# A change to a kernel

A Trainium2 kernel in raw Bass. Each change is traced through the code before it is run; then its result is given, and at the end why.

## The inputs

From the reference program:

~~~python
kernel_name = 'mk_flamingo_gated_d4_seqx_r4_f0add8'
~~~

The reference program's inputs, by name, type and shape:

~~~text
x: float32 [8, 256, 256]
ctx_768: float32 [8, 77, 192]
mask_BxS_bf1: bool [8, 256]
mask_BxS2_bf1: bool [8, 77]
g_xattn: float32 [4]
g_ffn: float32 [4]
L0_xattn_Wq: float32 [256, 128]
L0_xattn_Wk: float32 [192, 128]
L0_xattn_Wv: float32 [192, 256]
L0_xattn_W_film_in: float32 [256, 512]
L0_xattn_b_film_in: float32 [512]
L0_xattn_W_film_out: float32 [256, 512]
L0_xattn_b_film_out: float32 [512]
L0_xattn_g_norm_in: float32 [256]
L0_xattn_b_norm_in: float32 [256]
L0_xattn_g_norm_out: float32 [256]
L0_xattn_b_norm_out: float32 [256]
L0_xattn_g_ffn: float32 [256]
L0_xattn_b_ffn: float32 [256]
L0_xattn_W1: float32 [256, 1024]
L0_xattn_b1: float32 [1024]
L0_xattn_W2: float32 [1024, 256]
L0_xattn_b2: float32 [256]
L0_xattn_log_dt: float32 [256]
L0_xattn_A_re: float32 [256, 64]
L0_xattn_A_im: float32 [256, 64]
L0_xattn_C_re: float32 [256, 64]
L0_xattn_C_im: float32 [256, 64]
L0_xattn_D_skip: float32 [256]
L0_xattn_mod_gate: float32 []
L0_ffn_w_router: float32 [256, 8]
L0_ffn_w1: float32 [8, 256, 1024]
L0_ffn_b1: float32 [8, 1024]
L0_ffn_w2: float32 [8, 1024, 256]
L0_ffn_b2: float32 [8, 256]
L1_xattn_w_q: float32 [256, 1024]
L1_xattn_w_k: float32 [192, 1024]
L1_xattn_w_v: float32 [192, 1024]
L1_xattn_w_out: float32 [1024, 256]
L1_xattn_b_out: float32 [256]
L1_ffn_W1: float32 [8, 256, 1024]
L1_ffn_b1: float32 [8, 1024]
L1_ffn_W2: float32 [8, 1024, 256]
L1_ffn_b2: float32 [8, 256]
L1_ffn_Wr: float32 [256, 8]
L1_ffn_br: float32 [8]
L2_xattn_Wq: float32 [256, 1024]
L2_xattn_Wk: float32 [192, 1024]
L2_xattn_Wv: float32 [192, 1024]
L2_xattn_Wout: float32 [1024, 256]
L2_xattn_bout: float32 [256]
L2_ffn_router_w: float32 [8, 256]
L2_ffn_gate_w: float32 [8, 704, 256]
L2_ffn_up_w: float32 [8, 704, 256]
L2_ffn_down_w: float32 [8, 256, 704]
L3_xattn_Wq: float32 [256, 512]
L3_xattn_Wk: float32 [192, 512]
L3_xattn_Wv: float32 [192, 512]
L3_xattn_Wo: float32 [512, 256]
L3_xattn_bo: float32 [256]
L3_ffn_Wg: float32 [16, 256]
L3_ffn_We_gate: float32 [16, 128, 256]
L3_ffn_We_up: float32 [16, 128, 256]
L3_ffn_We_down: float32 [16, 256, 128]
L3_ffn_Ws_gate: float32 [512, 256]
L3_ffn_Ws_up: float32 [512, 256]
L3_ffn_Ws_down: float32 [256, 512]
L3_ffn_Wsg: float32 [1, 256]
~~~

## The kernel

This version passes the check below. Parts that the changes do not touch are left out, as marked.

~~~python
import math
from contextlib import ExitStack
import concourse.bass as bass
from concourse import mybir
F32 = mybir.dt.float32
F16 = mybir.dt.float16
U32 = mybir.dt.uint32
U8 = mybir.dt.uint8
ALU = mybir.AluOpType
ACT = mybir.ActivationFunctionType
X = mybir.AxisListType.X
P = 128
B, S, D = 8, 256, 256
NT = B * S // P
# ... lines 15 to 17 left out
GA = B * G
# ... lines 19 to 24 left out
NS4, LAGS = 64, S
# ... lines 26 to 28 left out
CAPACITY = int(1.5 * B * S * 2 / 8)
# ... lines 30 to 44 left out
def build(nc, a, out):
    ctx = ExitStack()
    with ctx:
# ... lines 48 to 52 left out
        xT = sb("xT", [P, 2, KD, B * S], F16)
# ... lines 54 to 89 left out
        xnd = nc.dram_tensor("normed_rows", [B * S, D], F32, kind="Internal").ap()
        xacc = nc.dram_tensor("residual_rows", [B * S + TROWS, D], F32, kind="Internal").ap()
# ... lines 92 to 136 left out
        prog = {"pe": [], "act": [], "dve": []}
# ... lines 138 to 158 left out
        class Norm:
# ... lines 160 to 164 left out
            def __init__(self, name, src, keep=None, affine=None, reloads=0, route=None):
                self.src, self.keep, self.affine, self.reloads, self.route = src, keep, affine, reloads, route
# ... lines 167 to 204 left out
            def dve_tiles(self):
                if self.keep is not None:
                    self.dve_kept(0)
                    with dve.Fori(0, NT // 4 - 1) as i:
# ... lines 209 to 213 left out
                with dve.Fori(0, NT // 4) as i:
# ... lines 215 to 228 left out
            def pe_tiles(self):
                if self.keep is not None:
                    for t in range(NT):
                        self.pe_tile(t, t % 4, self.keep[:, t, :])
                        if self.route and t >= 4:
                            self.route.logits(t - 4, self)
                    if self.route:
                        for t in range(NT - 4, NT):
                            self.route.logits(t, self)
                    return
                with pe.Fori(0, NT // 4) as i:
                    for k in range(4):
                        self.pe_tile(4 * i + k, k, xn[:, k])
            def act_tiles(self):
                with act.Fori(0, NT // 4) as i:
# ... lines 244 to 249 left out
        def norm_stage(n, stage):
# ... lines 251 to 254 left out
            prog["pe"] += [n.pe_tiles]
            if n.route is None:
                prog["dve"].append(lambda: barrier(dve, 2, stage))
                prog["act"].append(lambda: barrier(act, 1, stage))
                prog["pe"].append(lambda: barrier(pe, 0, stage))
        ROUTE_END = 3072
        ROUTE3_END = 4608
        WORK = ROUTE_END
        WSLOT = WORK + 5120
        ONEHOT = WSLOT + 8704
        route_sems = [sem("route_" + n) for n in ("logits_ready", "exp_arg_ready", "exp_ready", "chosen_ready",
                                                  "positions_ready", "tiles_ready", "one_hots_ready",
                                                  "tokens_ready", "lists_ready", "slots_ready",
                                                  "weights_ready", "weights_listed", "rows_ready")]
        class Route:
            def __init__(self, name, layer):
                self.layer = layer
                self.col, self.E = ROUTERS[layer]
                self.full, self.arg, self.ex, self.sel, self.pos, self.s_te, self.s_oh, self.s_tk, self.s_ls, self.s_ix, \
                    self.s_wr, self.s_wl, self.s_row = route_sems
                ne = self.ne = 16 if layer == 3 else 8
                self.rows_, self.nt_, self.cols_ = (P, 2 * STEPS3, 2 * STEPS3) if layer == 3 else (TROWS, NTILE, GATHERS)
                ntile, cols = self.nt_, self.cols_
                ar = Area()
                self.L = ar.f32(NT, 17)
                self.mx = ar.f32(NT, 8)
                self.ix = ar.f32(NT, 8)
                self.ixf = ar.f32(NT, 2)
                self.e = ar.f32(NT, 17)
                self.s = ar.f32(NT, 16)
                self.t = ar.f32(NT, 16)
                self.h = ar.f16(NT, 16)
                self.den = ar.f32(NT)
                self.oh = ar.f32(NT, 2, ne)
                self.pr = ar.f32(NT, 2, ne)
                self.pos2 = ar.f32(NT, ne)
                self.slot = ar.f32(NT, 2)
                self.thi = ar.f32(NT, 2)
                self.tlo = ar.f32(NT, 2)
                self.w2 = ar.f32(NT, 2)
                self.wh = ar.f16(2, NT, 2) if layer < 3 else None
                self.row = ar.f32(cols)
                self.pad = ar.f32(cols)
                self.to = ar.f32(cols).bitcast(U32) if layer < 3 else None
                self.from_ = ar.f32(NT, 2).bitcast(U32) if layer == 3 else None
                self.wsl = ar.f32(cols) if layer < 3 else None
                self.nt, self.base, self.cum = (ar.f32(ne) for _ in range(3))
                self.c88 = ar.f32(ne, ne)
                self.cmp = ar.f32(ntile, ne)
                self.tef, self.tel = ar.f32(ntile + 1), ar.f32(ntile + 1)
                self.te = ar.f32(ntile + 1).bitcast(U32)
                self.ids = ar.f32(cols).bitcast(U32)
                self.less = less[:] if layer < 3 else ar.f32(16, 16)
                assert ar.at <= (ROUTE3_END if layer == 3 else ROUTE_END), ar.at
                onehot = Area(ONEHOT)
                self.oh_lo = onehot.f16(2 * NT, P)
                self.oh_hi = onehot.f16(2 * NT, cols)
                self.oh_tok = onehot.f16(2 * NT, cols)
                self.end = onehot.at
            def tiles(self):
                layer, den, ne, rows_, ntile, cols = self.layer, self.den, self.ne, self.rows_, self.nt_, self.cols_
                total = ps[:, 5, NT * ne:NT * ne + ne]
                dve.tensor_scalar(self.nt, total, 1.0 / rows_, (rows_ - 1.0) / rows_ - 0.5 + 0.5 / rows_, ALU.mult, ALU.add)
                if layer == 1:
                    dve.tensor_reduce(den[:, 1:2], total, X, ALU.add)
# ... lines 320 to 326 stand in the diff
                    dve.tensor_copy(fits[:, 1:2], den[0:1, 2:3])
                dve.drain()
                dve.tensor_tensor(self.c88, bcast(self.nt, ne), self.less, ALU.mult)
                dve.drain()
                dve.tensor_reduce(self.base, self.c88, X, ALU.add)
                dve.drain()
                pos = ps[:, 5, 0:NT * ne].rearrange("p (t e) -> p t e", t=NT)
                dve.tensor_tensor(self.cum, self.base, self.nt, ALU.add)
                dve.scalar_tensor_tensor(self.pos2, bcast(self.base, NT), float(rows_), pos, ALU.mult, ALU.add)
                dve.drain()
                nth = iota16[0:1, 0:ntile].unsqueeze(2).to_broadcast([1, ntile, ne])
                dve.tensor_tensor(self.cmp[0:1], bcast(self.cum[0:1], ntile), nth, ALU.is_le)
                dve.tensor_tensor(self.pr, self.oh, self.pos2.unsqueeze(2).to_broadcast([P, NT, 2, ne]), ALU.mult)
                dve.drain()
                tef, tel = self.tef[0:1, 0:ntile], self.tel[0:1, 0:ntile]
                dve.tensor_reduce(tef, self.cmp[0:1], X, ALU.add)
                dve.tensor_reduce(self.slot, self.pr, X, ALU.add)
                dve.drain()
                dve.tensor_scalar(tef, tef, ne - 1.0, None, ALU.min)
                dve.tensor_scalar(self.thi, self.slot, 1.0 / P, 0.5 / P - 0.5, ALU.mult, ALU.add)
                dve.drain()
                if layer == 1:
                    dve.tensor_scalar(tel, iota16[0:1, 0:NTILE], 7.0, None, ALU.min)
                    dve.drain()
                    dve.tensor_tensor(tef, tef, tel, ALU.subtract)
                    dve.drain()
                    dve.tensor_scalar(tef, tef, den[0:1, 2:3], None, ALU.mult)
                    dve.drain()
                    dve.tensor_tensor(tef, tef, tel, ALU.add)
                    dve.drain()
                dve.tensor_copy(self.te[0:1, 0:ntile], tef)
                dve.tensor_scalar(self.thi, self.thi, ROUND, None, ALU.add)
                dve.drain().then_inc(self.s_te, 1)
                dve.tensor_scalar(self.thi, self.thi, ROUND, None, ALU.subtract)
                dve.drain()
                dve.scalar_tensor_tensor(self.tlo, self.thi, -float(P), self.slot, ALU.mult, ALU.add)
                dve.drain()
                for c in range(4):
                    n = slice(8 * c, 8 * c + 8)
                    hi, lo = (v[:, 4 * c:4 * c + 4, :].rearrange("p t k -> p (t k)").unsqueeze(2)
                              for v in (self.thi, self.tlo))
                    dve.tensor_tensor(self.oh_hi[:, n, :], bcast(iota16[:, 0:cols], 8),
                                      hi.to_broadcast([P, 8, cols]), ALU.is_equal)
                    dve.tensor_tensor(self.oh_lo[:, n, :], bcast(iota16[:], 8), lo.to_broadcast([P, 8, P]), ALU.is_equal)
                    dve.drain().then_inc(self.s_oh, 1)
            def lists(self):
                ne, cols = self.ne, self.cols_
                ids, w = ps[:, 6, 0:cols], wgt[:, :, 0:ne].unsqueeze(2).to_broadcast([P, NT, 2, ne])
                dve.tensor_tensor(self.oh, self.oh, w, ALU.mult)
                dve.drain()
                dve.tensor_reduce(self.w2, self.oh, X, ALU.add)
                dve.drain()
                dve.wait_ge(self.s_ls, self.layer + 1)
                dve.tensor_scalar(self.row, ids, 1.0, 0.0, ALU.subtract, ALU.max)
                dve.tensor_scalar(self.pad, ids, 0.0, None, ALU.is_equal)
                dve.drain()
                dve.tensor_copy(self.ids, self.row)
                if self.layer == 3:
                    dve.tensor_copy(self.from_, self.slot)
                dve.drain().then_inc(self.s_ix, 1)
                spare_rows = cst[:, C_TOK + NT:C_TOK + NT + 2]
                if self.layer == 3:
                    return
                dve.tensor_scalar(self.w2, self.w2, 1024.0, None, ALU.mult)
                pad = self.pad.rearrange("p (t q) -> p t q", q=2)
                dve.tensor_tensor(pad, pad, bcast(spare_rows, NTILE), ALU.mult)
# ... lines 393 to 402 left out
            def dve_slot_weights(self):
                dve.wait_ge(self.s_wl, self.layer + 1)
                dve.tensor_scalar(self.wsl, ps[:, 5, 0:GATHERS], 1.0 / 1024.0, None, ALU.mult)
                dve.drain().then_inc(self.s_row, 1)
# ... lines 407 to 413 left out
            def pe_part(self):
                ne, cols = self.ne, self.cols_
                pe.wait_ge(self.sel, self.layer + 1)
                pe.matmul(ps[:, 5, 0:NT * ne], tri[:], self.h[:, :, 0:ne], start=True, stop=True)
                for t in range(NT - 1):
                    rest = NT - 1 - t
                    src = self.h[:, t:t + 1, 0:ne].to_broadcast([P, rest, ne])
                    m = pe.matmul(ps[:, 5, (t + 1) * ne:NT * ne], ones[:], src, start=False,
                                  stop=True, skip_group_check=True)
                for t in range(NT):
                    m = pe.matmul(ps[:, 5, NT * ne:NT * ne + ne], ones[:], self.h[:, t, 0:ne], start=t == 0,
                                  stop=t == NT - 1)
                m.then_inc(self.pos, 1)
                for n in range(2 * NT):
                    if n % 8 == 0:
                        pe.wait_ge(self.s_tk, 4 * self.layer + n // 8 + 1)
                    m = pe.matmul(ps[:, 6, 0:cols], self.oh_lo[:, n, :], self.oh_tok[:, n, :], start=n == 0,
                                  stop=n == 2 * NT - 1)
                m.then_inc(self.s_ls, 1)
            def pe_slot_weights(self):
                pe.wait_ge(self.s_wr, self.layer + 1)
                for n in range(2 * NT):
                    for h, weighted in enumerate((self.oh_tok, self.oh_hi)):
                        m = pe.matmul(ps[:, 5, 0:GATHERS], self.oh_lo[:, n, :], weighted[:, n, :],
                                      start=n == 0 and h == 0, stop=n == 2 * NT - 1 and h == 1)
                m.then_inc(self.s_wl, 1)
# ... lines 440 to 449 left out
            def dve_part(self):
# ... lines 451 to 486 left out
                if layer == 3:
                    dve.tensor_tensor(self.less, bcast(iota, 16), iota.unsqueeze(2).to_broadcast([P, 16, 16]), ALU.is_lt)
                dve.drain()
                dve.wait_ge(self.ex, layer + 1)
                den = self.den[:]
                if layer == 2:
                    dve.tensor_reduce(den, e[:, :, 0:ne], X, ALU.add)
# ... lines 494 to 496 left out
                if layer != 2:
                    dve.tensor_reduce(den, s, X, ALU.add)
                    dve.drain()
                dve.reciprocal(den, den)
                dve.drain()
                dve.tensor_scalar(den, den, tg[:, 4 + layer:5 + layer], INV, ALU.mult, ALU.mult)
                dve.drain()
                dve.tensor_tensor(wgt[:, :, 0:ne], s, den.unsqueeze(2).to_broadcast([P, NT, ne]), ALU.mult)
# ... lines 505 to 512 left out
                if layer == 0:
                    dve.tensor_scalar(t2, ps[:, 5, 0:NT * 8].rearrange("p (t e) -> p t e", t=NT), float(CAPACITY), None, ALU.is_lt)
# ... lines 515 to 521 left out
        NCH = B * S // TOK
        Q = TOK // P
        class Ffn:
# ... lines 525 to 582 left out
            def pe_part(self):
# ... lines 584 to 633 left out
                self.schedule(pe.Fori, unit_up, unit_down, begin, end)
# ... lines 635 to 638 left out
            def act_part(self):
# ... lines 640 to 654 left out
                self.schedule(act.Fori, unit_up, nothing, nothing, nothing)
            def dve_part(self):
                def unit_up(i0, off, c, j):
                    n = self.unit(i0, off, c, j)
                    m, r, bk = self.cols[j], j % self.R, self.bank(j)
                    hf = ps[0:m, bk + 1 if self.gated else bk, :]
                    if self.gated:
                        dve.wait_ge(self.s_act, n + 1 + self.R)
                        dve.scalar_tensor_tensor(hf, hf, INV, self.hf[0:m, r, :], ALU.mult, ALU.mult)\
                            .then_inc(self.s_upfree, 1)
                    dve.wait_ge(self.s_hhi, n + 1)
                    dve.tensor_tensor(self.hh[0:m, r, 1, :], hf, self.hh[0:m, r, 0, :], ALU.subtract)\
                        .then_inc(self.s_h, 1)
                def unit_down(i0, off, c, j):
                    if not (self.each or j == self.nh - 1):
                        return
                    n = self.unit(i0, off, c, j)
                    dve.drain()
                    dve.wait_ge(self.s_hfree, n + 1 + self.R)
                    for q in range(Q):
                        t = c * Q + q
                        if self.each:
                            y = ps[:, 4 + 2 * (j % 2) + q // 2, (q % 2) * D:(q % 2 + 1) * D]
                        else:
                            y = ps[:, 4 + q, 0:D]
                        i = dve.scalar_tensor_tensor(self.dst[:, t, :], y, self.weight(t, i0 + off, j),
                                                     self.dst[:, t, :], ALU.mult, ALU.add)
                    i.then_inc(self.s_yfree, 1)
                self.schedule(dve.Fori, unit_up, unit_down, nothing, nothing)
        class Sorted:
            R, CR, LAG = 4, 4, 3
            def __init__(self, name, cols, act_fn, gated, route, before=None):
                self.name, self.cols, self.fn, self.gated = name, cols, act_fn, gated
                self.route, self.norm, self.layer = route, route.norm, route.layer
# ... lines 689 to 753 left out
            def walk(self, fori, eng):
                NH = self.NH
                def body(i, k, last):
                    nxt = (i, 1) if k == 0 else (i + 1, 0)
                    for j in range(NH):
                        nx = j + self.LAG
                        if nx < NH:
                            eng.up(i, k, nx)
                        elif not last:
                            eng.up(*nxt, nx - NH)
                        eng.down(i, k, j)
                        if j == self.turn_at and not last:
                            eng.turn(*nxt)
                eng.turn(0, 0)
                for j in range(self.LAG):
                    eng.up(0, 0, j)
                eng.slot_weights()
                with fori(0, NTILE // 2) as i:
                    body(i, 0, False)
                    body(i, 1, False)
                body(NTILE // 2, 0, True)
# ... lines 775 to 777 left out
            def sp_part(self, sp, hook):
                sp.wait_ge(s_end[2], self.norm.stage)
                sp.dma_start(xacc[0:B * S].rearrange("(t p) d -> p t d", p=P), x[:]).then_inc(s_xac, 16)
                if self.layer == 0:
                    sp.dma_start(xacc[B * S:B * S + TROWS].rearrange("(t p) d -> p t d", p=P), x[:, 0:2, :]).then_inc(s_xac, 16)
# ... lines 783 to 788 left out
                sp.wait_ge(self.route.s_te, self.layer + 1)
                n1, n2 = self.n1 // 2, self.n2 // 2
                for t in range(NTILE):
                    k = t % 2
                    e = sp.value_load(self.route.te[0:1, t:t + 1], min_val=0, max_val=7)
# ... lines 794 to 803 left out
        class SortedPE:
            def __init__(self, F):
                self.F, self.slot_weights = F, F.route.pe_slot_weights
# ... lines 807 to 866 left out
        class SortedDVE:
            def __init__(self, F):
                self.F, self.slot_weights = F, F.route.dve_slot_weights
            def turn(self, i, k):
                F = self.F
                dve.wait_ge(F.s_th, F.tile(i, k) + 1)
                dve.tensor_tensor(F.xe[:, k, 1, :], ps[:, 6 + k, :], F.xe[:, k, 0, :], ALU.subtract).then_inc(F.s_tl, 1)
            def up(self, i, k, j):
                F = self.F
                n, m, r = F.unit(i, k, j), F.cols[j], F.part(k, j)
                hf = F.up_out(k, j, 1 if F.gated else 0)
                if F.gated:
                    dve.wait_ge(F.s_act, n + 1)
                    dve.scalar_tensor_tensor(hf, hf, INV, F.hf[0:m, r, :], ALU.mult, ALU.mult).then_inc(F.s_upfree, 1)
                dve.wait_ge(F.s_hhi, n + 1)
                dve.tensor_tensor(F.hh[0:m, r, 1, :], hf, F.hh[0:m, r, 0, :], ALU.subtract).then_inc(F.s_h, 1)
            def down(self, i, k, j):
                F = self.F
                if j == F.NH - 1:
                    dve.wait_ge(F.s_hfree, F.unit(i, k, j) + 1)
                    dve.wait_ge(F.s_yf, F.tile(i, k) + 1)
                    for q in range(2):
                        m = dve.tensor_scalar(F.ysb[:, k, q * D:(q + 1) * D], ps[:, 4 + k, q * D:(q + 1) * D],
                                              F.route.wsl[:, bass.ds(4 * i + (2 * k + q), 1)], None, ALU.mult)
                    m.then_inc(F.s_y, 1)
        class SortedPool:
            def __init__(self, F, pool):
                self.F, self.pool = F, pool
            def run(self, hook):
                F, pool = self.F, self.pool
                pool.wait_ge(F.route.s_ix, F.layer + 1)
# ... lines 898 to 905 left out
            def rows(self, hook):
                F, pool = self.F, self.pool
                for t in range(NTILE):
                    if t >= 2:
                        pool.wait_ge(F.s_tf, F.tiles + t - 1)
                    for q in range(2):
                        n = 2 * t + q
                        pool.indirect_dma_start(F.xin[:, t % 2, q, :], None, xnd,
                                                bass.IndirectOffsetOnAxis(ap=F.route.ids[:, n:n + 1], axis=0))\
# ... lines 915 to 921 left out
            def add(self, t):
# ... lines 923 to 925 left out
                if t == 0:
                    pool.wait_ge(F.route.s_row, F.layer + 1)
# ... lines 928 to 931 left out
                for q in range(2):
                    n = 2 * t + q
                    pool.indirect_dma_start(xacc, bass.IndirectOffsetOnAxis(ap=F.route.to[:, n:n + 1], axis=0),
# ... lines 935 to 940 left out
        class Sparse:
            def __init__(self, route, prev):
                self.route, self.norm = route, route.norm
# ... lines 944 to 960 left out
            def sp_part(self, sp):
# ... lines 962 to 967 left out
                sp.wait_ge(self.route.s_te, 4)
                for t in range(2 * STEPS3):
                    e = sp.value_load(self.route.te[0:1, t:t + 1], min_val=0, max_val=15)
# ... lines 971 to 987 left out
            def pool_part(self, pool):
                pool.wait_ge(self.route.s_ix, 4)
                pool.wait_ge(s_xnd, 64 * 4)
                for t in range(2 * STEPS3):
                    pool.indirect_dma_start(self.xin[:, t, :], None, xnd,
                                            bass.IndirectOffsetOnAxis(ap=self.route.ids[:, t:t + 1], axis=0))\
# ... lines 994 to 996 left out
                for c in range(4):
                    for t in range(4 * c, 4 * c + 4):
                        for j in range(2):
                            pool.indirect_dma_start(self.yv[:, j, t, :], None, ysd,
                                                    bass.IndirectOffsetOnAxis(ap=self.route.from_[:, t, j:j + 1], axis=0))\
# ... lines 1002 to 1006 left out
            def pe_part(self):
                for c in range(2):
                    pe.wait_ge(self.s_in[c], 32 * self.rounds[c] + 16 * STEPS3)
                self.pe_turn(0)
                self.pe_turn(1)
                self.pe_up(0)
                for s_ in range(STEPS3):
                    if s_ + 2 < STEPS3:
                        self.pe_turn(s_ + 2)
                    if s_ + 1 < STEPS3:
                        self.pe_up(s_ + 1)
                    self.pe_down(s_)
# ... lines 1019 to 1077 left out
            def dve_part(self):
                self.dve_turn(0)
                self.dve_turn(1)
                self.dve_up(0)
                for s_ in range(STEPS3):
                    if s_ + 2 < STEPS3:
                        self.dve_turn(s_ + 2)
                    if s_ + 1 < STEPS3:
                        self.dve_up(s_ + 1)
                for c in range(4):
                    dve.wait_ge(self.s_yv(c), 32 * self.rounds[c % 2] + (16 * STEPS3 if c < 2 else 0) + 128)
                    for t in range(4 * c, 4 * c + 4):
                        for j in range(2):
                            m = dve.scalar_tensor_tensor(x[:, t, :], self.yv[:, j, t, :], self.route.w2[:, t, j:j + 1],
                                                         x[:, t, :], ALU.mult, ALU.add)
                            dve.drain()
                    m.then_inc(self.s_h, 1)
# ... lines 1095 to 1107 left out
        class Attn:
            def __init__(self, name, jobq, jobk, inner, dh, layer, merged, before=None):
# ... lines 1110 to 1116 left out
                self.q = ar.f16(2, self.NC, S)
                self.o = ar.f16(2, self.NC, S)
# ... lines 1119 to 1132 left out
                self.pT = ar.f16(2, 2, self.NB, S)
# ... lines 1134 to 1147 left out
                self.tr0 = before.tr0 + 16 * B * before.G if before else 0
# ... lines 1149 to 1151 left out
            def events(self, T):
                G_, last = self.G, B * self.G
# ... lines 1154 to 1164 left out
                if 0 <= T - 3 < last:
                    pb, pg = divmod(T - 3, G_)
                    ev.append(("pvhalf" if self.merged and pg % 2 == 0 else "pv", pb, pg))
                    if not self.merged and pg % 2 == 1 and pb + 1 < B:
                        ev.append(("v", pb + 1, pg // 2))
                if T < last and b + 1 < B and not self.merged:
# ... lines 1171 to 1173 left out
                if T < last and self.merged and g % 2 == 0:
                    if g > 0 and b + 1 < B:
# ... lines 1176 to 1184 left out
            def plan(self):
# ... lines 1186 to 1192 left out
                self.tail = [e for T in range(B * G_, B * G_ + 4) for e in self.events(T)]
                self.tail_act = [e for T in range(B * G_, B * G_ + 4) for e in self.uses_first(T)]
                bodies = [[e for T in range(b * G_, (b + 1) * G_) for e in self.events(T)] for b in range(B)]
                self.bodies_act = [[e for T in range(b * G_, (b + 1) * G_) for e in self.uses_first(T)] for b in range(B)]
                rel = [[(k, b - n, g) for k, b, g in body] for n, body in enumerate(bodies)]
                self.bodies = bodies
                self.h = next(h for h in range(B) if rel[h] == rel[B - 2])
                assert all(r == rel[self.h] for r in rel[self.h:B - 1])
# ... lines 1201 to 1214 left out
            def walk(self, fori, eng):
                on_act = isinstance(eng, AttnACT)
                bodies, tail = (self.bodies_act, self.tail_act) if on_act else (self.bodies, self.tail)
                for e in self.first:
                    eng.event(*e, 0)
                for body in bodies[:self.h]:
                    for e in body:
                        eng.event(*e, 0)
                with fori(0, B - 1 - self.h) as i:
                    for e in bodies[self.h]:
                        eng.event(*e, i)
                for e in bodies[B - 1] + tail:
                    eng.event(*e, 0)
# ... lines 1228 to 1302 left out
            def q_entries(self, i):
                r = []
                for c0 in range(0, self.NC, 2):
                    def fill(bk, c0=c0):
                        for c in range(2):
                            for k in range(KD):
                                m = mm3(ps[:, bk, c * S:(c + 1) * S], lambda h: self.wq(h, k, c0 + c),
                                        lambda h: xT[:, h, k, bass.ds(i * S, S)], k == 0, k == KD - 1)
# ... lines 1311 to 1315 left out
        class AttnPE:
# ... lines 1317 to 1364 left out
            def pv(self, g, bk, k):
                A = self.A
                if A.merged:
                    at = 0 if k == "pvhalf" else S
                    for kc in range(5):
                        rows = A.kc[kc]
                        m = mm3(ps[:, bk, at:at + S], lambda h: A.v[0:rows, h, kc, g * P:(g + 1) * P],
                                lambda h: A.pT[0:rows, g % 2, h, kc, :], kc == 0, kc == 4)
                else:
                    for c in range(2):
                        for b in range(2):
                            hd = 2 * c + b
                            col = (4 * g + hd) * A.dh
                            m = mm3(ps[b * 64:(b + 1) * 64, bk, c * S:(c + 1) * S],
# ... lines 1379 to 1470 left out
        class AttnSP:
            def __init__(self, A, sp):
                self.A, self.sp = A, sp
            def run(self, between):
                A, sp = self.A, self.sp
                for T in range(B * A.G):
# ... lines 1477 to 1494 left out
        def attn_stage(A, stage):
            A.odrain = odrain(A)
            def pe_part():
                for j in sorted({A.jobq, A.jobk}):
                    pe.wait_ge(s_w, j + 1)
                if not A.merged:
                    pe.wait_ge(A.s_z, 1)
                A.walk(pe.Fori, AttnPE(A))
                pe.drain().then_inc(s_wfree, len({A.jobq, A.jobk}))
                barrier(pe, 0, stage)
            def act_part():
                if not A.merged:
                    act.wait_ge(A.s_z, 1)
                A.walk(act.Fori, AttnACT(A))
                barrier(act, 1, stage)
            def dve_part():
                if not A.merged:
                    dve.memset(A.k[:, :, :, :].rearrange("p h c n -> p (h c n)"), 0.0)
                    dve.memset(A.hl[:].rearrange("p r t h (c n) -> p (r t h c) n", n=P)[:, :, G:P], 0.0)
                else:
                    dve.memset(A.hl[:].rearrange("p r t h n -> p (r t h) n")[:, :, GA:5 * P], 0.0)
                dve.tensor_scalar(sm[:, 4, 0:1], tg[:, A.layer:A.layer + 1], INV, None, ALU.mult)
                if A.merged:
                    dve.drain()
                else:
                    dve.drain().then_inc(A.s_z, 1)
                A.walk(dve.Fori, AttnDVE(A))
                barrier(dve, 2, stage)
            prog["pe"].append(pe_part)
            prog["act"].append(act_part)
            prog["dve"].append(dve_part)
# ... lines 1526 to 1529 left out
        class KGen:
# ... lines 1531 to 1567 left out
            def dve_part(self):
# ... lines 1569 to 1667 left out
            def pe_part(self):
                pe.wait_ge(self.s_t, 1)
                for g in range(D // 8):
                    l = self.e2[:, 8 * g:8 * g + 8, :].rearrange("p d a -> p (d a)")
                    r = self.e1[:, 8 * g:8 * g + 8, :].rearrange("p d a -> p (d a)")
                    m = pe.matmul(ps[:, g // 4, (g % 4) * P:(g % 4 + 1) * P], l, r, start=True, stop=True)
                    if g % 4 == 3:
                        m.then_inc(self.s_k, 1)
            def store(self):
# ... lines 1677 to 1680 left out
                for e in range(8):
                    act.dma_start(kdram[:, 127:127 + S, :].rearrange("(g e) (a b) c -> e a g (b c)", e=8, b=16)[e],
# ... lines 1683 to 1691 left out
        tz = L0.f16(TR, TG, S, 2)
# ... lines 1693 to 1696 left out
        class Attn0:
            def __init__(self):
                ar = Area(ystart)
                self.q = ar.f16(2, S)
# ... lines 1701 to 1707 left out
                self.den = ar.f32(2, H0)
                self.am = ar.f32(2, G)
                self.amT = ar.f16(2, S)
                self.mb = ar.f32(B, G)
# ... lines 1712 to 1715 left out
                assert ar.at <= tz0 + TR * TG * S
# ... lines 1717 to 1733 left out
            def walk(self, fori, step):
                step(-1, False, False, True)
                step(0, False, True, True)
                with fori(0, B - 2) as i:
                    step(i + 1, True, True, True)
                step(B - 1, True, True, False)
                step(B, True, False, False)
            def pe_part(self):
                pe.wait_ge(s_w, J_X0 + 1)
                pe.wait_ge(self.s_z, 1)
                self.walk(pe.Fori, self.pe_step)
            def pe_step(self, i, prev, rounds, nxt):
# ... lines 1746 to 1750 left out
                if prev:
# ... lines 1752 to 1754 left out
                    for k in range(KC):
                        m = mm3(ps[0:G, 4, S:S + D], cx(i - 1, k), self.w0(2304 + 256 + k * D, D, CP), k == 0, k == KC - 1)
                if nxt:
                    for k in range(KC):
                        mm3(ps[:, 0, 0:G], self.w0(2304 + k * P, P, CP), cx(i + 1, k), k == 0, k == KC - 1)
                    for k in range(KD):
                        m = mm3(ps[:, 0, P:P + S], self.w0(k * P, P), lambda h: xT[:, h, k, bass.ds((i + 1) * S, S)],
# ... lines 1762 to 1764 left out
                if prev:
                    for c in range(KD):
                        m = mm3(ps[:, 5, c * S:(c + 1) * S], lambda h: self.v[0:G, h, c * P:(c + 1) * P],
# ... lines 1768 to 1774 left out
                if prev:
                    pe.wait_ge(self.s_lo, 3 * q + 2)
                    pe.wait_ge(s_pst, film_steps[0])
                    for t in range(2):
                        for bank, at in ((self.FIN[t], 256), (self.FOUT[t], 1280)):
                            r0 = 2 * D * (at == 1280)
                            pe.matmul(ps[:, bank, :], ones[0:33, :], frow[0:33, r0:r0 + 2 * D], start=True, stop=False)
                            for k in range(KD):
                                m = mm3(ps[:, bank, :], lambda h: xT[:, h, k, bass.ds((i - 1) * S + t * P, P)],
# ... lines 1784 to 1794 left out
            def act_part(self):
                act.wait_ge(self.s_z, 1)
                self.walk(act.Fori, self.act_step)
            def act_step(self, i, prev, rounds, nxt):
                q = i + 1
                act.wait_ge(self.s_f, 3 * q + 1)
                if prev:
                    act.activation(self.amT[0:G, 0, :], ps[0:G, 4, 0:S], ACT.Copy)
                    m = act.activation(self.v[0:G, 0, :], ps[0:G, 4, S:S + D], ACT.Copy, scale=INV)
                if nxt:
                    for o, v in self.kblocks(0):
                        act.activation(o, v, ACT.Copy, scale=INV)
                    m = act.activation(self.q[:, 0, :], ps[:, 0, P:P + S], ACT.Copy, scale=INV)
# ... lines 1808 to 1823 left out
                act.activation(xT[:, 0, :, bass.ds((i - 1) * S, S)], shaped(ps[:, 5, :], (KD, S)), ACT.Copy)\
# ... lines 1825 to 1837 left out
            def dve_part(self):
                dve.tensor_tensor(iota16[:].rearrange("p (a b) -> p a b", b=16),
                                  cst[:, C_K16:C_K16 + 8].unsqueeze(2).to_broadcast([P, 8, 16]),
                                  bcast(iota, 8), ALU.add)
                dve.tensor_tensor(less[:], bcast(iota[:, 0:8], 8), iota[:, 0:8].unsqueeze(2).to_broadcast([P, 8, 8]), ALU.is_lt)
                dve.tensor_scalar(tok1[:], cst[:, C_TOK:C_TOK + NT], 1.0, None, ALU.add)
                dve.wait_ge(s_rows, N_ROWS)
                dve.tensor_copy(self.mb[:].rearrange("p a b -> p (a b)"), mk8[:])
                dve.tensor_copy(tmk[:], tm8[:])
                dve.memset(self.k[:].rearrange("p a b -> p (a b)"), 0.0)
                dve.drain()
                dve.tensor_scalar(self.mb[:], self.mb[:], -NEG, NEG, ALU.mult, ALU.add)
                dve.tensor_scalar(tmk[:], tmk[:], 1.0 / H0, None, ALU.mult)
                dve.scalar_tensor_tensor(sm[:, 5], mean[:], -1.0, rstd[:], ALU.mult, ALU.mult)
                dve.drain().then_inc(self.s_z, 1)
                self.walk(dve.Fori, self.dve_step)
            def dve_step(self, i, prev, rounds, nxt):
# ... lines 1855 to 1863 left out
                if prev:
                    dve.tensor_tensor(self.amT[0:G, 1, :], ps[0:G, 4, 0:S], self.amT[0:G, 0, :], ALU.subtract)
                    m = dve.scalar_tensor_tensor(self.v[0:G, 1, :], ps[0:G, 4, S:S + D], INV, self.v[0:G, 0, :],
                                                 ALU.mult, ALU.subtract)
                if nxt:
                    for (o, v), (oh, _) in zip(self.kblocks(1), self.kblocks(0)):
                        dve.scalar_tensor_tensor(o, v, INV, oh, ALU.mult, ALU.subtract)
                    m = dve.scalar_tensor_tensor(self.q[:, 1, :], ps[:, 0, P:P + S], INV, self.q[:, 0, :],
# ... lines 1872 to 1875 left out
                if prev:
                    dve.wait_ge(self.s_hi, 2 * q + 2)
                    dve.tensor_tensor(xT[:, 1, :, bass.ds((i - 1) * S, S)], shaped(ps[:, 5, :], (KD, S)),
                                      xT[:, 0, :, bass.ds((i - 1) * S, S)], ALU.subtract).then_inc(self.s_lo, 1)
# ... lines 1880 to 1895 left out
                dve.tensor_reduce(self.den[:], self.e[:], X, ALU.add)
                dve.drain()
                dve.reciprocal(self.den[:], self.den[:])
                dve.drain()
                dve.tensor_tensor(self.den[:], self.den[:],
                                  tmk[:, bass.ds(2 * i, 2)].unsqueeze(2).to_broadcast([P, 2, H0]), ALU.mult)
                dve.drain()
                dve.tensor_tensor(self.e[:], self.e[:], self.den[:].unsqueeze(3).to_broadcast([P, 2, H0, G]), ALU.mult)
# ... lines 1904 to 1934 left out
        class Conv:
# ... lines 1936 to 1940 left out
            def act_part(self):
                with act.Fori(0, D // TG // TR) as i:
                    for par in range(TR):
                        g = TR * i + par
                        act.wait_ge(self.s_tfree, g + 1)
                        src = bass.AP(tensor=kdram.tensor, offset=g * (TG * KROW * 2),
                                      ap=[[2, P], [KROW * 2, TG], [1, 2 * S]])
                        act.dma_start(tz[:, par].rearrange("p d l c -> p d (l c)"), src).then_inc(self.s_t[par], 16)
            def pe_part(self):
                with pe.Fori(0, D // TG // TR) as i:
                    for par in range(TR):
                        g = TR * i + par
                        pe.wait_ge(self.s_t[par], 16 * (i + 1))
                        pe.wait_ge(self.s_yfree, g + 1)
                        for k in range(TG):
                            d = g * TG + k
                            o = ps[:, par, k * NT:(k + 1) * NT]
                            def uu(h, a0=0, st=1):
                                return u[:, h, a0::st, bass.ds(d, 1)].rearrange("p t o -> p (t o)")
                            mm3(o, lambda h: tz[:, par, k, 0:P, h], lambda h: uu(h), True, True)
                            for a_, b_ in ((0, 0), (0, 1), (1, 0)):
                                m = pe.matmul(o[:, 1::2], tz[:, par, k, P:2 * P, a_], uu(b_, 0, 2), start=False,
                                              stop=True, skip_group_check=True)
                        m.then_inc(self.s_y, 1)
                        pe.drain().then_inc(self.s_tfree, 1)
                pe.drain().then_inc(s_wfree, 1)
            def dve_part(self):
                with dve.Fori(0, D // TG // TR) as i:
                    for par in range(TR):
                        g = TR * i + par
                        dve.wait_ge(self.s_y, g + 1)
                        yg, fg, xg = (v[:, :, bass.ds(g * TG, TG)].rearrange("p t d -> p d t") for v in (y, f0s, xtext))
                        dve.tensor_tensor(yg, shaped(ps[:, par, 0:TG * NT], (TG, NT)), fg, ALU.mult).then_inc(self.s_yfree, 1)
                        dve.drain()
                        dve.tensor_tensor(yg, yg, xg, ALU.add)
# ... lines 1976 to 1984 left out
        def norm(n):
            n.stage = stage[0]
            norm_stage(n, stage[0])
            if n.route is None:
                stage[0] += 1
        kg = KGen()
        prog["dve"].append(kg.dve_part)
        prog["act"].append(kg.act_part)
        prog["pe"].append(kg.pe_part)
        prog["dve"].append(lambda: dve.wait_ge(kg.s_kd, 160))
        finish_stage()
        prog["dve"].append(lambda: dve.wait_ge(s_x, 16))
        prog["pe"].append(lambda: pe.wait_ge(s_cdone, 1))
        prog["act"].append(lambda: act.wait_ge(s_cdone, 1))
        def load_rows():
            act.dma_start(rows[:], a["rows"].partition_broadcast(P)).then_inc(s_rows, 16)
        prog["act"].append(load_rows)
        norm(Norm("n0", x, keep=xtext))
        inner_stats = Norm("n0in", xtext)
        prog["dve"].append(inner_stats.dve_stats)
        prog["act"].append(inner_stats.act_stats)
        a0 = Attn0()
        prog["dve"].append(a0.dve_part)
        prog["act"].append(a0.act_part)
        prog["pe"].append(a0.pe_part)
        finish_stage()
        cv = Conv()
        prog["dve"].append(cv.dve_part)
        prog["act"].append(cv.act_part)
        prog["pe"].append(cv.pe_part)
        finish_stage()
        norm(Norm("n0f", y, affine=(row(R_GF), row(R_BF))))
        no_weight = lambda t, e, j: INV
        mlp_up = lambda w, g, k, j: w[:, k * 1024 + j * P:k * 1024 + (j + 1) * P]
        mlp_down = lambda w, j: w[:, 2048 + j * D:2048 + (j + 1) * D]
        f0 = Ffn("mlp0", J_F0, 0, [P] * 8, ACT.Gelu, mlp_up, mlp_down, False, 0, 0, no_weight, y, single=True)
        prog["dve"].append(f0.dve_part)
        prog["act"].append(f0.act_part)
        prog["pe"].append(lambda: pe.wait_ge(s_tmp, N_TMP + 64))
        prog["pe"].append(f0.pe_part)
        last0 = Norm("n0out", y)
        def out0():
            dve.drain()
            last0.dve_stats()
            with dve.Fori(0, NT) as t:
                last0.normalise(xn[:, 0], t)
                dve.drain()
                dve.tensor_tensor(xn[:, 0], xn[:, 0], row(R_GOUT), ALU.mult)
                dve.drain()
                dve.tensor_tensor(xn[:, 0], xn[:, 0], row(R_BOUT), ALU.add)
                dve.drain()
                dve.scalar_tensor_tensor(x[:, t, :], xn[:, 0], tg[:, 0:1], x[:, t, :], ALU.mult, ALU.add)
                dve.drain()
        prog["dve"].append(out0)
        prog["act"].append(last0.act_stats)
        finish_stage()
        def route(layer):
            r = Route(f"route{layer}", layer)
            r.norm = Norm(f"n{layer}e", x, keep=Area(ROUTE3_END if layer == 3 else ROUTE_END).f32(NT, D), route=r)
            norm(r.norm)
            prog["dve"].append(r.dve_part)
            prog["act"].append(r.act_part)
            prog["pe"].append(r.pe_part)
            if layer == 3:
                finish_stage()
            return r
        def experts(F, dense=None):
            def act_part():
                F.walk(act.Fori, SortedACT(F))
                F.added(act)
# ... lines 2055 to 2060 stand in the diff
                    act.drain().then_inc(s_xr[c], 16)
            def either(eng, sparse, full):
                if dense is None:
                    return sparse()
                with eng.If(fits_of(eng, F.route.layer)):
# ... lines 2066 to 2074 stand in the diff
            prog["pe"].append(f.pe_part)
        by_expert = lambda t, e, j: wgt[:, bass.ds(t, 1), bass.ds(e, 1)].rearrange("p a b -> p (a b)")
        e0 = Sorted("moe0", [P] * 8, ACT.Relu, False, route(0))
        experts(e0)
        finish_stage()
        norm(n1 := Norm("n1", x, keep=Area(ROUTE_END).f32(NT, D), reloads=1))
        attn_stage(a1 := Attn("a1", J_X1, J_X1 + 1, 1024, 64, 1, False), stage[0])
        stage[0] += 1
        e1 = Sorted("moe1", [P] * 8, ACT.Gelu, False, route(1))
        experts(e1, Ffn("dense1", 0, 4, [P] * 8, ACT.Gelu, None, None, False, 72, 9, by_expert, x, area=ONEHOT, experts=e1, before=f0))
        finish_stage()
        norm(n2 := Norm("n2", x, keep=Area(ROUTE_END).f32(NT, D), reloads=2))
        attn_stage(a2 := Attn("a2", J_X2, J_X2 + 1, 1024, 128, 2, True, a1), stage[0])
        stage[0] += 1
        cols2 = [P] * 5 + [64]
        e2 = Sorted("moe2", cols2, ACT.Silu, True, route(2), before=e0)
        experts(e2)
        finish_stage()
        norm(n3 := Norm("n3", x, keep=Area(ROUTE_END).f32(NT, D), reloads=3))
        attn_stage(a3 := Attn("a3", J_X3, J_X3, 512, 64, 3, False, a2), stage[0])
        stage[0] += 1
        r3 = route(3)
        up3s = lambda w, g, k, j: w[:, g * 1024 + k * 512 + j * P:g * 1024 + k * 512 + (j + 1) * P]
        down3s = lambda w, j: w[:, 2048 + j * D:2048 + (j + 1) * D]
        shared = lambda t, e, j: wgt[:, bass.ds(t, 1), 16:17].rearrange("p a b -> p (a b)")
        ffn(Ffn("shared3", J_SH, 0, [P] * 4, ACT.Silu, up3s, down3s, True, None, None, shared, x, single=True, area=r3.end))
        finish_stage()
        e3 = Sparse(r3, e2)
        prog["dve"].append(e3.dve_part)
        prog["act"].append(e3.act_part)
        prog["pe"].append(e3.pe_part)
        finish_stage()
        class Piece:
            def __init__(self, src, rows_, n, job=None, at=0, first=False, last=False, dram=None):
                self.src, self.rows, self.n, self.job, self.at = src, rows_, n, job, at
                self.first, self.last, self.dram = first, last, dram
                self.number = len(pieces)
                self.staged = sum(p.dram is not None for p in pieces)
                self.last_of_group = False
                pieces.append(self)
        pieces = []
        def job_pieces(job, parts):
            r = []
            for n, (src, rows_, at) in enumerate(parts):
                w = src.shape[1]
                r.append(Piece(src, rows_, w, job=job, at=at, first=n == 0, last=n == len(parts) - 1).number)
            return r
        def halves(name):
            v = a[name]
            h = v.shape[1] // 2
            return [(v[:, 0:h], v.shape[0], 0), (v[:, h:2 * h], v.shape[0], h)]
        def expert_pieces(name, layer, cuts):
            r = []
            for e in range(8):
                for n, (c0, c1) in enumerate(cuts):
                    at = c0 + (8 if layer < 2 and n == 1 else 0)
                    r.append(Piece(a[name][e][:, c0:c1], P, c1 - c0,
                                   dram=wd[layer][e][:, at:at + c1 - c0]).number)
                if layer == 2:
                    r.append(Piece(a[name + "r"][e], 64, D, dram=wd[2][e][:, 4096:4096 + D]).number)
            pieces[r[-1]].last_of_group = True
            return r
        HOOKS = {}
        full_cuts = [(0, 2048), (2048, 4096)]
        STREAM = job_pieces(J_X0, [(a["wx0"][:, 0:1280], P, 0), (a["wx0"][:, 1280:2304], P, 1280), (a["wx0c"], CP, 2304)])
# ... lines 2140 to 2153 left out
        for F, ps_ in HOOKS.items():
# ... lines 2155 to 2226 left out
        def _(sp):
# ... lines 2228 to 2259 left out
            for step_ in STREAM:
# ... lines 2261 to 2266 left out
                elif isinstance(step_, Attn):
# ... lines 2268 to 2278 left out
                    assert len(beside) <= step_.G * B // (1 if step_ is a3 else 2)
# ... lines 2280 to 2360 left out
def kernel(**inputs):
# ... lines 2362 to 2423 left out
    return c(res.results[0]["out_x"].transpose(1, 0, 2).reshape(B, S, D))
~~~

## The check

Each version is built for the chip and then run in the instruction-level simulator with its race detector on. The run must end, and the outputs must be finite and agree with the reference within bounds. A version can fail by a data race, a semaphore race, a deadlock, NaN or inf, wrong values, a read of memory that it has not written, or a refusal by the build. The simulator fills memory that was never written with NaN and refuses most reads of bytes that still belong to an earlier tile.

## Change 1, to the kernel above

~~~diff
--- before.py
+++ after.py
@@ -320,7 +320,7 @@
                 dve.drain()
                 dve.tensor_scalar(self.nt, self.nt, ROUND, None, ALU.add)
                 if layer == 1:
-                    dve.tensor_scalar(den[:, 2:3], den[:, 1:2], 2.0 * B * S + 0.5, None, ALU.is_lt)
+                    dve.tensor_scalar(den[:, 2:3], den[:, 1:2], 0.5, None, ALU.is_lt)
                 dve.drain()
                 dve.tensor_scalar(self.nt, self.nt, ROUND, None, ALU.subtract)
                 if layer == 1:
@@ -2055,6 +2055,13 @@
                 for c in range(4):
                     act.dma_start(x[:, 4 * c:4 * c + 4, :], xacc[4 * c * P:4 * (c + 1) * P].rearrange("(t p) d -> p t d", p=P))\
                         .then_inc(s_xr[c], 16)
+            def dve_dense():
+                F.route.dve_slot_weights()
+                dense.dve_part()
+            def pe_dense():
+                F.route.pe_slot_weights()
+                pe.wait_ge(F.route.s_row, F.layer + 1)
+                dense.pe_part()
             def act_dense():
                 dense.act_part()
                 for c in range(4):
@@ -2066,9 +2073,9 @@
                     sparse()
                 with eng.Else():
                     full()
-            prog["dve"].append(lambda: either(dve, lambda: F.walk(dve.Fori, SortedDVE(F)), dense and dense.dve_part))
+            prog["dve"].append(lambda: either(dve, lambda: F.walk(dve.Fori, SortedDVE(F)), dense and dve_dense))
             prog["act"].append(lambda: either(act, act_part, dense and act_dense))
-            prog["pe"].append(lambda: either(pe, lambda: F.walk(pe.Fori, SortedPE(F)), dense and dense.pe_part))
+            prog["pe"].append(lambda: either(pe, lambda: F.walk(pe.Fori, SortedPE(F)), dense and pe_dense))
         def ffn(f):
             prog["dve"].append(f.dve_part)
             prog["act"].append(f.act_part)
~~~

### Trace

1. The diff, hunk by hunk.
 - Hunk 1: in `Route.tiles`, for layer 1, the comparison that writes `den[:, 2:3]` uses the constant 0.5 in place of `2.0 * B * S + 0.5` (4096.5).
 - Hunk 2: adds `dve_dense` (`dve_slot_weights`, then `dense.dve_part`) and `pe_dense` (`pe_slot_weights`, a wait on `s_row`, then `dense.pe_part`). It touches PSUM bank 5, `route.wsl`, `oh_lo`/`oh_hi`/`oh_tok`, and `s_wr`, `s_wl`, `s_row`.
 - Hunk 3: the Else branches of DVE and PE call the new functions. ACT keeps `act_dense`.

2. The flag. `total` is `ps[:, 5, NT*ne:NT*ne+ne]`, which PE sums over 16 tiles of `h` through `ones`, so its 8 columns hold tokens per expert. `den[:, 1:2]` sums them: two choices for each of 2048 tokens gives 4096. Before, 4096 < 4096.5 gives 1. Now 4096 < 0.5 gives 0, and so does any nonempty count. `fits[:, 1:2]` becomes 0, and layer 1 always takes Else. The operand form is unchanged: one fp32 immediate, `is_lt`.

3. Does a zero flag spoil the expert list? `tel = min(iota, 7)`. The code forms `(tef - tel) * den[0:1, 2:3] + tel`, which with 0 gives `tel`: t=0 gives 0, t=5 gives 5, and t=7 to the last give 7. `value_load` bounds the value to 0..7, so it is legal. Each of the 8 experts appears in order, which is what a dense walk over experts needs. The multiply reads the flag several drains after its write, and the drains stand between the steps.

4. Does every engine choose the same branch? The printed `either` calls `fits_of(eng, F.route.layer)` for DVE, ACT and PE. The bodies of `fits_of` and of the Pool branch are left out. All have one flag as source where printed; the rest is undecided by visible lines.

5. Semaphores shared between layers. `route_sems` is one list for all `Route` objects, with thresholds `self.layer + 1` on `s_wl` and `s_row`. In layer 0 the sparse walk calls `eng.slot_weights()` once: `s_wl` = 1, `s_row` = 1. In layer 2, `dve_slot_weights` waits `s_wl` >= 3 and the pool's `add` waits `s_row` >= 3. A layer 1 that raises neither would leave both at 2 after layer 2's own increment could have occurred; for `s_wl` the DVE would stop there. The new functions supply exactly these increments: PE's last matmul makes `s_wl` = 2, and DVE's drain makes `s_row` = 2. Layer 2 then reaches 3 and 3.

6. Could the old dense code already raise them, making the counts double? The printed `Ffn.dve_part` ends in `self.schedule(dve.Fori, unit_up, unit_down, nothing, nothing)` and has no increment of either. Lines 584 to 633, 635 to 638 and 640 to 654 of `Ffn` are left out, so PE and ACT cannot be checked. No printed line makes a double increment.

7. Is there a cycle in the added pair? PE: `pe.wait_ge(self.s_wr, 2)`, then 2 x 32 matmuls (n = 0..31, h = 0, 1), then `s_wl` = 2, then wait `s_row` >= 2. DVE: wait `s_wl` >= 2, `tensor_scalar` to `wsl`, drain with `s_row` = 2, then `dense.dve_part`. Nothing in the DVE pair needs PE's dense work, so PE is released. What raises `s_wr` lies in left-out lines. The printed `lists` computes `w2` and scales it by 1024 for layers below 3 right before the gap at 393. If that is where it rises, it comes in route code that precedes the branch. A producer in `SortedACT.slot_weights` would hang, since `act_dense` does not call it; that class is not printed.

8. Accumulation flags in bank 5. n=0, h=0 has `start=True`; the last has `stop=True`. The output is [128, GATHERS], one bank, one group. The earlier occupants are the position sums, which `tiles` reads into `pos2` and `nt`. DVE does these reads before `lists`, which waits for `s_ls`. If `s_wr` follows `lists`, PE's overwrite is ordered. The same call runs in layer 0 over the same position sums.

9. Does the dense path collide with bank 5? Its `unit_down` uses `4 + q`, banks 4 to 7 (Q depends on unseen `TOK`). PE's first dense matmul comes after `pe.wait_ge(F.route.s_row, 2)`. That value is raised by the drain following DVE's read of `ps[:, 5, 0:GATHERS]`. The Trainium skill's PSUM page says two engines may not touch one bank and quadrant at once, and it asks for a completion guard; an increment on a drain is described there as such. Bank 6, with the ids, was read by DVE in `lists` ahead of that same drain. Both are therefore clear.

10. SBUF overlap: the dense `Ffn` has `area=ONEHOT`, the base where `oh_lo`, `oh_hi` and `oh_tok` live. The new matmuls read them.
 - DVE: its first `hh` write follows the `s_wl` wait, so all 64 reads are complete.
 - ACT: `act_dense` has no new wait. Can its first `hh` write overtake the reads? It needs an up-projection result, and PE issues that after `s_row`, hence after `s_wl`. The leading lines of `act_part` are hidden, but a write of activations needs PE's matmul.
 - Weights sent by SP into that area could race, but their buffer placement is not printed.

11. New read of `wsl`? In Else nothing printed reads it; the dense weight is `by_expert`, reading `wgt[:, t, e]`. `wsl` has its own space in the route area, below ROUTE_END by the assert, so the write harms nothing at ONEHOT.

12. Values. The sparse path yields, per token, the sum of two expert outputs times their weight. The dense path sums all eight times `wgt`, written from `s` times `den`. The name `sel` and the top-two counts suggest `s` holds zeros for unchosen experts; `w2` sums the same `wgt` masked by `oh`. Scaling is alike: `ps * wsl` against `y * wgt`. Results should agree within rounding.

13. Residual: SP copies `x` to `xacc` while dense DVE updates `x` in place. Some guard is needed, and printed DVE lines have none on `s_xac`; PE's `begin` is left out and could gate it through `s_hfree`. This is undecided. On the return, `act_dense` raises each `s_xr[c]` by 16, as the loads would, so those counts remain level.

14. Weighing. The change exercises the dense branch and adds the two shared increments it visibly lacked. The riskiest new access is PE's read of the one-hot area that the dense buffers overlay, with bank 5 beside it; DVE's `s_wl` wait orders its own writes there, and `pe.wait_ge(F.route.s_row, F.layer + 1)` holds PE's dense work until bank 5 has been read. The remaining risks are in hidden lines: first a hang from a count that the dense path leaves short, next a race on `x` with the SP copy. The printed lines show no failure, so the forecast is a pass with moderate confidence.

Verdict before the run: it passes the check (chance of passing: 62 in 100).

### Result

The version passed the check.

## Why change 1 passed

A near version deadlocked:

~~~text
DeadlockException: Deadlock detected!
simulate(): machine quiescent with 7 timeline(s) still parked — deadlock:
  The program has branches, so an instruction said to be still to come may never run.
  Core 0: DVE is stuck at I-22908 (TensorScalarPtr, kernel.py:405): route_weights_listed (Sem139) is 2 and must be >= 3. PE I-9248 (Matmult, kernel.py:437) would have added 1, but PE has gone past it and it hasn't run.
  Core 0: ACT is stuck at I-17745 (Activation, kernel.py:864): moe2_gate_product_done (Sem234) is 3 and must be >= 4. DVE I-22922 (TensorScalarPtr, kernel.py:880) would add 1, but comes 5 instructions after I-22908, where DVE is stuck; 38 more instructions would add to it.
[cut]
~~~

From that version to this one:

~~~diff
--- before.py
+++ after.py
@@ -2056,4 +2056,11 @@
                     act.dma_start(x[:, 4 * c:4 * c + 4, :], xacc[4 * c * P:4 * (c + 1) * P].rearrange("(t p) d -> p t d", p=P))\
                         .then_inc(s_xr[c], 16)
+            def dve_dense():
+                F.route.dve_slot_weights()
+                dense.dve_part()
+            def pe_dense():
+                F.route.pe_slot_weights()
+                pe.wait_ge(F.route.s_row, F.layer + 1)
+                dense.pe_part()
             def act_dense():
                 dense.act_part()
@@ -2067,7 +2074,7 @@
                 with eng.Else():
                     full()
-            prog["dve"].append(lambda: either(dve, lambda: F.walk(dve.Fori, SortedDVE(F)), dense and dense.dve_part))
+            prog["dve"].append(lambda: either(dve, lambda: F.walk(dve.Fori, SortedDVE(F)), dense and dve_dense))
             prog["act"].append(lambda: either(act, act_part, dense and act_dense))
-            prog["pe"].append(lambda: either(pe, lambda: F.walk(pe.Fori, SortedPE(F)), dense and dense.pe_part))
+            prog["pe"].append(lambda: either(pe, lambda: F.walk(pe.Fori, SortedPE(F)), dense and pe_dense))
         def ffn(f):
             prog["dve"].append(f.dve_part)
~~~

`sum < 0.5` is 0 for any count of one or more, so layer 1 always takes Else. The near version already had that threshold, since the second diff does not alter it. What it lacked is the handshake. All routes share `route_sems`, and the printed waits on `s_wl` and `s_row` count to the layer number plus one. So each of layers 0 to 2 must add one to `s_wl` and one to `s_row`, whichever branch runs.

With `dense.pe_part` alone, layers 0 and 2 bring `s_wl` to 2. Layer 2's `dve.wait_ge(self.s_wl, self.layer + 1)` needs 3. The message says this: `route_weights_listed` is 2 and must be >= 3, and PE has gone past I-9248 without running it. That is likely the sparse branch's copy in layer 1. ACT's stall in `moe2_gate_product_done` follows from DVE's. Now `pe_slot_weights` and `dve_slot_weights` run in Else too, so layer 2 reaches 3.

The added matmuls read `oh_lo`, in the area that `area=ONEHOT` gives the dense path, as well as `oh_hi` and `oh_tok`, and write bank 5. `pe.wait_ge(F.route.s_row, F.layer + 1)` holds PE's dense work until DVE has read bank 5 and drained. DVE's own dense writes follow its `s_wl` wait. No run shows the version without that PE wait.

The trace in hindsight. Step 5 decided it, with step 7 showing that the pair has no cycle. Step 5 is false in part: "would leave both at 2". Without the pair `s_wl` stands at 2, but `s_row` stays at 1, because DVE stops at its `s_wl` wait before the drain that would add layer 2's increment.

Steps 4, 6, 7, 12 and 13 rested partly on left-out lines: `fits_of`, the hidden parts of `Ffn`, the producer of `s_wr`, the zeros in `s`, and the order of the `xacc` copy. The pass settles for this simulated run that the engines agree on a branch, that `s_wr` arrives, that no race was reported and that the values hold. It settles nothing about the chip.

To carry over. When a change makes a runtime branch take its other side, count every semaphore that later layers share by an absolute threshold and see that both sides add the same. Where work is added to one side to even the counts, check that what reuses its buffers and PSUM bank waits for its last reader.
